# A change to a kernel

A Trainium2 kernel in raw Bass. Each change is traced through the code before it is run; then its result is given, and at the end why.

## The inputs

From the reference program:

~~~python
kernel_name = 'mk_perceiver_d2_seqx_r2_b53e89'
~~~

The reference program's inputs, by name, type and shape:

~~~text
x: float32 [32, 32, 512]
ctx_1024: float32 [32, 257, 512]
L0_attn_w_qkv: float32 [1536, 512]
L0_attn_w_proj: float32 [512, 512]
L0_attn_q_norm_w: float32 [32]
L0_attn_k_norm_w: float32 [32]
L0_ffn_gate_w: float32 [512, 32]
L0_ffn_gate_b: float32 [32]
L0_ffn_w1: float32 [32, 512, 2048]
L0_ffn_b1: float32 [32, 2048]
L0_ffn_w2: float32 [32, 2048, 512]
L0_ffn_b2: float32 [32, 512]
L1_xattn_Wq: float32 [512, 512]
L1_xattn_bq: float32 [512]
L1_xattn_Wk: float32 [512, 512]
L1_xattn_bk: float32 [512]
L1_xattn_Wv: float32 [512, 512]
L1_xattn_bv: float32 [512]
L1_xattn_Wo: float32 [512, 512]
L1_xattn_bo: float32 [512]
L1_attn_norm_g: float32 [512]
L1_attn_norm_b: float32 [512]
L1_attn_qw: float32 [512, 512]
L1_attn_kw: float32 [512, 512]
L1_attn_vw: float32 [512, 512]
L1_attn_ow: float32 [512, 512]
L1_attn_ob: float32 [512]
L1_attn_ffn_norm_g: float32 [512]
L1_attn_ffn_norm_b: float32 [512]
L1_attn_w1: float32 [1024, 512]
L1_attn_b1: float32 [1024]
L1_attn_w2: float32 [512, 1024]
L1_attn_b2: float32 [512]
L1_ffn_w_freq_real: float32 [512, 512]
L1_ffn_w_freq_imag: float32 [512, 512]
L1_ffn_bias: float32 [512]
~~~

## The kernel

This version passes the check below. Parts that the changes do not touch are left out, as marked.

~~~python
import numpy as np
from contextlib import ExitStack
import concourse.bass as bass
from concourse import mybir
B, T, D = 32, 32, 512
S = 257
P = 128
NT = B * T // P
HD = D // 2 + 1
NB = P // T
H, DH = 16, 32
HG, HQ = 4, 4
KD = D // P
SC = 128
SJ = 3
SL = S - 2 * SC
E, F = 32, 2048
CAP = 77
CAPP = 96
ST = 3
FT = F // P
F2 = 2 * D
FT2 = F2 // P
BIGROW = 4096.0
LN_EPS, RMS_EPS, GN_EPS = 1e-5, 1e-6, 1e-5
fp32 = mybir.dt.float32
u32 = mybir.dt.uint32
ALU = mybir.AluOpType
ACT = mybir.ActivationFunctionType
AX = mybir.AxisListType
class Steps:
    def __init__(self, eng, sem):
        self.eng, self.sem, self.base, self.per, self.i, self.k = eng, sem, 0, 0, None, 0
    def loop(self, i, per, first):
        self.base += self.k - first * per
        self.i, self.per, self.k = i, per, 0
    def leave(self, end):
        assert self.k == self.per, f"the loop's turn has {self.k} steps, not {self.per}"
        self.base += end * self.per
        self.i, self.k = None, 0
    def step(self, ins):
        ins.then_inc(self.sem, 1)
        self.k += 1
        at = self.base + self.k
        self.eng.wait_ge(self.sem, at if self.i is None else self.i * self.per + at)
def run(stage):
    for _ in stage:
        pass
def interleave(order, **stages):
    for key in order:
        if key in stages:
            next(stages[key], None)
    for key, stage in stages.items():
        for _ in stage:
            raise AssertionError(f"a piece of {key} is left")
def perceiver_kernel(nc, x, ctx, ctxT, wqkv0T, wproj0T, qkw, qkw_sw, cosT, sinS, gate_w, gate_b,
# ... lines 57 to 60 left out
    HB = 4
    with ExitStack() as st:
        def sem(name):
            return st.enter_context(nc.semaphore(name))
        WORDS = 53160
        arena = st.enter_context(nc.sbuf_tensor("arena", [P, WORDS], fp32))
        ps = st.enter_context(nc.psum_tensor("ps", [P, 8, 512], fp32))
        uidx = st.enter_context(nc.sbuf_tensor("uidx", [P, 2, 2, NT], u32))
        def view(off, *dims):
            n = int(np.prod(dims))
            assert off + n <= WORDS, (off, dims)
            a = arena[:, off:off + n]
            if len(dims) == 2:
                a = a.rearrange("p (a b) -> p a b", a=dims[0])
            if len(dims) == 3:
                a = a.rearrange("p (a b c) -> p a b c", a=dims[0], b=dims[1])
            if len(dims) == 4:
                a = a.rearrange("p (a b c d) -> p a b c d", a=dims[0], b=dims[1], c=dims[2])
            return a
        class Region:
            def __init__(self, off, size):
                self.at, self.end = off, off + size
            def take(self, *dims):
                n = int(np.prod(dims))
                assert self.at + n <= self.end, (dims, self.at + n - self.end)
                self.at += n
                return view(self.at - n, *dims)
        keep = Region(0, WORDS)
# ... lines 89 to 91 left out
        id_sb, tri_sb, ones_sb, gones_sb = (keep.take(P) for _ in range(4))
# ... lines 93 to 99 left out
        mv, stats, rstd, veps = keep.take(2), keep.take(6), keep.take(1), keep.take(1)
        half_sb = keep.take(2 * H)
        xn, xnT = keep.take(D), keep.take(KD, P)
        fold_sb = keep.take(T)
        RW = KD * F
        ring_off = [[keep.at + (2 * a + b) * RW for b in range(2)] for a in range(2)]
        w1_sb = [view(ring_off[s][0], KD, F) for s in range(2)]
        w2_sb = [view(ring_off[s][1], FT, D) for s in range(2)]
# ... lines 108 to 115 left out
        CW, SW = rA.take(2, DH), rA.take(2, DH)
        cos_sb, sin_sb, qkw_sb, qkws_sb = rA.take(DH), rA.take(DH), rA.take(2, DH), rA.take(2, DH)
        W = Region(work_off, work_size)
# ... lines 119 to 137 left out
        W = Region(work_off, work_size)
# ... lines 139 to 142 left out
        W = Region(work_off, work_size)
        h0, xe0, xe1, h1 = W.take(ST, HB, HB * T), W.take(D), W.take(D), W.take(ST, HB, HB * T)
        hT, xe_sb = [h0, h1], [xe0, xe1]
        b2_sb, xeT, y_sb = [], [], []
        for _ in range(2):
            b2_sb.append(W.take(D))
            xeT.append(W.take(KD, CAPP))
            y_sb.append(W.take(D))
        rH = Region(NT * D, NT * D)
        h_sb, yp_sb = rH.take(ST, D), rH.take(ST, D)
        yg = view(ring_off[1][0], 2 * NT, D)
        rC = Region(ring_off[0][0], RW)
        WkT_sb, WvT_sb, WqT_sb, WoT_sb = (rC.take(KD, D) for _ in range(4))
# ... lines 156 to 159 left out
        W = Region(work_off, work_size)
# ... lines 161 to 176 left out
        clast, clastT, vlast_all = rC.take(D), rC.take(KD, B), rC.take(D)
        mxc, nmx, smc, rsc = (rC.take(HG) for _ in range(4))
        oTc = rC.take(D)
        NL = HQ * NB
# ... lines 181 to 203 left out
            "pr_sub", "pr_exp", "oh_rdy", "cnt_ps", "idx_rdy", "scattered"))
        w1_in, w2_in, b2_in, xe_in, y_stored = ([sem(f"{n}{s}") for s in range(2)] for n in (
            "w1_in", "w2_in", "b2_in", "xe_in", "y_stored"))
        xeT_ps, xeT_rdy, h_ps, h_out, hT_ps, hb_rdy, hT_rdy, y_ps, yp_out, fold_ps, y_rdy, fold_set = (sem(n) for n in (
            "xeT_ps", "xeT_rdy", "h_ps", "h_out", "hT_ps", "hb_rdy", "hT_rdy", "y_ps", "yp_out", "fold_ps", "y_rdy",
            "fold_set"))
        b1_ps = sem("b1_ps")
        gathered, gathered0, moe_added, wK_in, wF_in = (sem(n) for n in ("gathered", "gathered0", "moe_added", "wK_in", "wF_in"))
        ctxc_in = [sem(f"ctxc_in{s}") for s in range(2)]
# ... lines 213 to 215 left out
        clast_in, clT_ps, clT_rdy, vlast_ps, vlast_rdy, vlast_out, vlast_in, vlast_zero, last_ps, lastX_rdy = (
            sem(n) for n in ("clast_in", "clT_ps", "clT_rdy", "vlast_ps", "vlast_rdy", "vlast_out", "vlast_in",
                             "vlast_zero", "last_ps", "lastX_rdy"))
# ... lines 219 to 225 left out
        SCALE = DH ** -0.5
        N_CONST = 7
        WA, WK, WC, WF = 6, 3, 16, 2
        q4 = [slice(32 * q, 32 * q + 32) for q in range(4)]
        PLAN_A = "gzawgawgzgagzaga"
        PLAN_C = ("ct" "cct" "cct" "cc"
                  "ct" "ccth" "ccth" "cth" "c"
                  "ct" "cct" "cct" "ct" "c"
                  "ct" "cct" "ccc" "ct")
        NV = 2
        NXT = 2 * KD + 1
        def v_before(i, b): return NV * (NB * i + b)
        def v_after(i, b): return NV * (NB * i + (b + 1))
        def bS(q): return q
        def bV(n): return n
        def bT(j): return (2, 3)[j]
        def bK(m): return m
        bLast = 1
        bPV = 4
        def rows(ap):
            return ap.rearrange("(k p) n -> p k n", p=P)
        def wait(eng, s, value):
            if not (isinstance(value, int) and value <= 0):
                eng.wait_ge(s, value)
        def first_at(eng, i, tile, s, value):
            if isinstance(i, int) and i == tile:
                eng.wait_ge(s, value)
# ... lines 253 to 265 left out
        def phase_c(eng, head, cross, tail, my, per, after_head=None):
            run(head(0))
            if after_head is not None:
                after_head()
            interleave(PLAN_C, c=cross(0, True), h=head(1))
            with eng.Fori(1, NT - 1) as i:
                if my is not None:
                    my.loop(i, per, 1)
                interleave(PLAN_C, c=cross(i, True), t=tail(i - 1), h=head(i + 1))
            if my is not None:
                my.leave(NT - 1)
            interleave(PLAN_C, c=cross(NT - 1, False), t=tail(NT - 2))
            run(tail(NT - 1))
        block = st.enter_context(nc.Block())
        @block.sync
        def _(sp):
            sp.dma_start(x_sb[:, 0, :], x[0:P, :]).then_inc(x0_in, 16)
            sp.dma_start(id_sb, ident).then_inc(id_in, 16)
            def load_ctxT(i):
                sp.dma_start(ctxT_sb.rearrange("p b k s -> p b (k s)"),
                             ctxT[bass.ts(i, NB)].rearrange("b k p s -> b (k p) s").rearrange(
                                 "b (p k) s -> p b (k s)", k=KD)).then_inc(ctxT_in, 16)
            def load_ctx(i):
                sp.dma_start(ctx_sb.rearrange("p b j d -> p b (j d)"),
                             ctx[bass.ts(i, NB), 0:2 * SC, :].rearrange("b (p j) d -> p b (j d)", j=2)
                             ).then_inc(ctx_in, 16)
                sp.dma_start(ctxL_sb[0:SL, :, :], ctx[bass.ts(i, NB), 2 * SC:S, :].rearrange("b s d -> s b d")
                             ).then_inc(ctx_in, 16)
# ... lines 294 to 300 left out
            def next_ctx(i):
                sp.wait_ge(x1_ps, i)
                load_ctxT(i)
                sp.wait_ge(gated_ps, i)
                load_ctx(i)
# ... lines 306 to 311 left out
            for e in range(0, E, 4):
                sp.dma_start(xe_dram[e * CAP:(e + 4) * CAP, :].rearrange("(e c) d -> c e d", c=CAP),
                             zeros[0:CAP, :, :]).then_inc(xe_zeroed, 16)
            with sp.Fori(2, NT) as i:
                next_ctx(i)
# ... lines 317 to 319 left out
            def load_w1(e, s):
                wait(sp, h_ps, ST * (e - 1))
                sp.dma_start(w1_sb[s], rows(w1[e])).then_inc(w1_in[s], 16)
            def load_w2(e, s):
                wait(sp, y_ps, ST * (e - 1))
                sp.dma_start(w2_sb[s].rearrange("p (n c) d -> p n (c d)", n=HB),
                             w2[e].rearrange("(n p c) d -> p n (c d)", n=HB, c=HB)).then_inc(w2_in[s], 16)
            def load_rows(e, s):
                wait(sp, xeT_ps, e - 1)
                sp.dma_start(xe_sb[s][0:CAP, :], xe_dram[bass.ts(e, CAP), :]).then_inc(xe_in[s], 16)
            sp.wait_ge(gate_ps, NT)
            load_w1(0, 0)
# ... lines 332 to 343 left out
            def load_c(sm, *pairs):
                for dst, src in pairs:
                    sp.dma_start(dst, src).then_inc(sm, 16)
            sp.wait_ge(h_ps, ST * (E - 1))
            load_c(wK_in, (WkT_sb, rows(WkT)), (bk_sb, bk), (bq_sb, bq))
            load_c(wC_in, (WvT_sb, rows(WvT)), (WqT_sb, rows(WqT)), (WoT_sb, rows(WoT)))
            sp.wait_ge(y_ps, ST * (E - 1))
            load_c(wC_in, (wqkv1_sb, rows(wqkv1T)), (ow_sb, rows(owT)))
            def load_ctxc(bb, s):
                sp.dma_start(ctxT_c[:, :, s * S:(s + 1) * S],
                             ctxT[bb].rearrange("k p s -> p k s")).then_inc(ctxc_in[s], 16)
            load_ctxc(0, 0)
            for s in range(2):
                sp.wait_ge(y_stored[s], 16 * (E // 2))
            sp.dma_start(clast[0:B, :], ctx[:, S - 1:S, :].rearrange("b s d -> b (s d)")).then_inc(clast_in, 16)
            load_ctxc(1, 1)
            load_c(wC_in, (bv_sb, bv.partition_broadcast(P)), (bo_sb, bo.partition_broadcast(P)),
# ... lines 361 to 365 left out
            def load_vlast(i):
                rows4 = xe_dram[bass.ts(i, NB), :].rearrange("b (g q d) -> b g q d", g=HG, q=HQ)
                for q in range(HQ):
                    sp.dma_start(vlast_c[q * NB:(q + 1) * NB, :, q4[q]], rows4[:, :, q, :]).then_inc(vlast_in, 16)
            sp.wait_ge(vlast_rdy, 1)
            sp.dma_start(xe_dram[0:B, :], vlast_all[0:B, :]).then_inc(vlast_out, 16)
# ... lines 372 to 374 left out
            def tile_c(i, more):
                for b in range(2, NB):
                    sp.wait_ge(v_ps, v_after(i, b - 2))
                    load_ctxc(NB * i + b, b % 2)
                if more:
                    for b in range(2):
                        sp.wait_ge(v_ps, v_after(i, b + 2))
                        load_ctxc(NB * i + (NB + b), b)
                    sp.wait_ge(pv_ps, i + 1)
                    load_vlast(i + 1)
            def store(i):
                sp.wait_ge(out_rdy, i + 1)
                sp.dma_start(out[bass.ts(i, P), :], x_sb[:, bass.ds(i, 1), :].rearrange("p a d -> p (a d)")
                             ).then_inc(stored, 16)
# ... lines 389 to 397 left out
        def _(pool):
            pool.memset(zeros, 0.0).then_inc(zeros_set, 1)
            pool.memset(half_sb, -0.5).then_inc(half_set, 1)
            pool.wait_ge(half_set, 1)
            def root(src, dst, ready, value, done):
                pool.wait_ge(ready, value)
                pool.tensor_tensor(dst, src, half_sb[:, 0:src.shape[-1]], ALU.pow).then_inc(done, 1)
            def norm_root(a, n):
                root(veps, rstd, ln_stats[a], n + 1, ln_rstd[a])
            def gated(i):
                norm_root(0, i)
                yield
                yield
                yield
                yield
                norm_root(1, i)
                yield
                yield
            def scored(i):
                yield
                root(ms, rs, ms_rdy, i + 1, rs_rdy)
                yield
                yield
                yield
                yield
            def attended(i):
                yield
                yield
                norm_root(2, i)
                yield
            def routed(i):
                yield
                yield
            phase_a(pool, gated, scored, attended, routed, iter(()), None, None)
            pool.wait_ge(idx_rdy, 2)
            pool.wait_ge(xe_zeroed, 16 * (E // 4))
            for i in range(NT):
                for k in range(2):
                    pool.indirect_dma_start(
                        out=xe_dram, out_offset=bass.IndirectOffsetOnAxis(ap=uidx[:, 0, k, i:i + 1], axis=0),
                        in_=xhat[:, i, :], in_offset=None, bounds_check=E * CAP - 1, oob_is_err=False
                    ).then_inc(scattered, 16)
            def load_b2(e, s):
                pool.dma_start(b2_sb[s][0:CAP, :],
                               b2[bass.ts(e, 1), :].rearrange("a d -> (a d)").partition_broadcast(CAP)
                               ).then_inc(b2_in[s], 16)
            def store_y(e, s, more):
                pool.wait_ge(y_rdy, e + 1)
                pool.dma_start(y_dram[bass.ts(e, CAP), :], y_sb[s][0:CAP, :]).then_inc(y_stored[s], 16)
                if more:
                    load_b2(e + 2, s)
            for s in range(2):
# ... lines 450 to 453 left out
            for s in range(2):
                store_y(E - 2 + s, s, False)
            for s in range(2):
                pool.wait_ge(y_stored[s], 16 * (E // 2))
            for i in range(NT):
                for k in range(2):
                    pool.indirect_dma_start(
                        out=yg[:, 2 * i + k, :], out_offset=None, in_=y_dram,
                        in_offset=bass.IndirectOffsetOnAxis(ap=uidx[:, 1, k, i:i + 1], axis=0)
                    ).then_inc(gathered if i else gathered0, 16)
            def head(i):
                norm_root(0, NT + i)
                yield
                yield
                yield
            def cross(i, more):
                for _ in range(7 * NB):
                    yield
# ... lines 472 to 493 left out
        def _(act):
            def xT_out(a, n, bank, gain=None, shift=None, dst=xnT):
                act.wait_ge(xT_ps[a], n + 1)
                if gain is None:
                    act.activation(dst, ps[:, bank, :].rearrange("p (k t) -> p k t", k=KD), ACT.Copy
                                   ).then_inc(xT_rdy[a], 1)
                    return
                for k in range(KD):
                    ins = act.activation(dst[:, k, :], ps[:, bank, k * P:(k + 1) * P], ACT.Identity,
                                         bias=shift[:, k:k + 1], scale=gain[:, k:k + 1])
                    ins.then_inc(xT_rdy[a], 1)
            def spectral_chunk(m):
                for half in range(2):
                    n = 2 * m + half
                    act.wait_ge(at_ps, n + 1)
                    if n >= 2:
                        act.wait_ge(at_sb, 2 * (n - 1))
                    act.activation(tmpM[:, half, :], ps[:, 2 * half + 1, 0:HD], ACT.Copy).then_inc(at_tmp, 1)
            def spectral():
                spectral_chunk(0)
                yield
                spectral_chunk(1)
                yield
            def gated(i):
# ... lines 518 to 524 left out
                act.activation(hTA[0:SC, 0:2, :], ps[0:SC, 0, 0:2 * P].rearrange("p (j t) -> p j t", j=2), ACT.Copy
                               ).then_inc(hTA_rdy, 1)
                act.activation(hTA[0:SL, 2, :], ps[0:SL, 0, 2 * P:3 * P], ACT.Copy).then_inc(hTA_rdy, 1)
                yield
                yield
                xT_out(1, i, 3)
                yield
            def scored(i):
# ... lines 533 to 536 left out
                yield
                wait(act, oTA_ps, i)
                act.activation(vA, ps[:, 6, :], ACT.Copy).then_inc(vA_rdy, 1)
                yield
                act.wait_ge(qkT_ps, 2 * i + 1)
# ... lines 542 to 550 left out
            def attended(i):
                act.wait_ge(sA_rdy, i + 1)
                act.activation(pA, sA, ACT.Exp).then_inc(pA_rdy, 1)
                yield
                act.wait_ge(oTA_ps, i + 1)
                act.activation(oTA, ps[:, 7, :].rearrange("p (k t) -> p k t", k=KD), ACT.Copy).then_inc(oTA_rdy, 1)
                yield
                yield
            def routed(i):
                xT_out(2, i, 7)
                yield
                yield
# ... lines 563 to 577 left out
            def rows_out(e, s):
                act.wait_ge(xeT_ps, e + 1)
                act.activation(xeT[s][:, :, 0:CAP], ps[:, 7, 0:KD * CAP].rearrange("p (k c) -> p k c", k=KD),
                               ACT.Copy).then_inc(xeT_rdy, 1)
            def hidden_out(e):
                for t in range(ST):
                    act.wait_ge(h_ps, ST * e + (t + 1))
                    act.activation(h_sb[:, t, :], ps[:, t, :], ACT.Copy).then_inc(h_out, 1)
            def gelu_out(e, s):
                for t in range(ST):
                    act.wait_ge(hb_rdy, ST * e + (t + 1))
                    act.activation(hT[s][:, t], hT[s][:, t], ACT.Gelu).then_inc(hT_rdy, 1)
            rows_out(0, 0)
            with act.Fori(0, E // 2 - 1) as i:
# ... lines 592 to 600 left out
            def head(i):
                yield
                xT_out(0, NT + i, 6)
                yield
                yield
            def keys_out(bb):
                for m in range(KD):
                    act.wait_ge(k_ps, KD * bb + (m + 1))
                    act.activation(kT_c[:, m, :], ps[:, bK(m), 0:S], ACT.Identity,
                                   bias=bk_sb[:, m:m + 1], scale=1.0).then_inc(k_ev, 1)
                    if m == 1:
                        yield
            def cross(i, more):
                for b in range(NB):
# ... lines 615 to 622 left out
                    for j in range(2):
                        act.wait_ge(pt_ps, 2 * bb + (j + 1))
                        act.activation(PT_c[:, j, :], ps[:, bT(j), :], ACT.Copy).then_inc(pt_ev, 1)
                    yield
                    if b < NB - 1 or more:
# ... lines 628 to 631 left out
                    if b == NB - 1:
                        act.wait_ge(pv_ps, i + 1)
                        act.activation(oTc, ps[:, bPV, :], ACT.Copy).then_inc(oT_c, 1)
                    yield
            def tail(i):
# ... lines 637 to 641 left out
                for a in range(2):
                    act.activation(qk1[:, a, :], ps[:, 6 + a, :], ACT.Square, accum_out=ssq[:, a:a + 1]
                                   ).then_inc(ssq_rdy, 1)
                act.activation(v1, ps[:, 5, :], ACT.Copy).then_inc(v1_rdy, 1)
                act.wait_ge(nrm_rdy, i + 1)
                act.activation(qk1[:, 0, :], ps[:, 6, :], ACT.Copy, scale=nrm[:, 0:1]).then_inc(q1_rdy, 1)
                yield
                act.wait_ge(qkT1_ps, i + 1)
# ... lines 650 to 657 left out
                act.wait_ge(oT1_ps, i + 1)
                act.activation(oT1, ps[:, 7, :], ACT.Copy).then_inc(oT1_rdy, 1)
                yield
                yield
# ... lines 662 to 672 left out
                yield
                yield
            act.wait_ge(wK_in, 16 * WK)
            act.wait_ge(y_ps, ST * E)
            run(keys_out(0))
            act.wait_ge(clT_ps, 1)
            act.activation(clastT, ps[:, 5, 0:KD * B].rearrange("p (k b) -> p k b", k=KD), ACT.Copy).then_inc(clT_rdy, 1)
            act.wait_ge(wC_in, 16 * WC)
            phase_c(act, head, cross, tail, None, None)
        @block.vector
        def _(dve):
            my = Steps(dve, dve_step)
            TT, TS, STT = dve.tensor_tensor, dve.tensor_scalar, dve.scalar_tensor_tensor
            def bc(ap, *shape):
                return ap.broadcast_to(list(shape))
            def layer_norm(a, src, dst, n, done=None):
                dve.drain()
                dve.bn_stats(stats, src)
                dve.drain()
                my.step(dve.bn_aggr(mv, stats))
                TS(veps, mv[:, 1:2], LN_EPS, None, ALU.add).then_inc(ln_stats[a], 1)
                dve.wait_ge(ln_rstd[a], n + 1)
                ins = TS(dst, src, mv[:, 0:1], rstd, ALU.subtract, ALU.mult)
                if done is None:
                    my.step(ins)
                else:
                    ins.then_inc(done, 1)
            my.step(dve.memset(PTb, 0.0))
            dve.memset(Kbd, 0.0).then_inc(bd_zero, 1)
            def tile_of(a, i):
                if isinstance(i, int):
                    return a[:, i, :]
                return a[:, bass.ds(i, 1), :].rearrange("p a d -> p (a d)")
# ... lines 706 to 746 left out
            def attended(i):
# ... lines 748 to 759 left out
                for b in range(NB):
                    dve.tensor_copy(PTb[q4[b], :, q4[b]], pT[q4[b]]).then_inc(PTb_rdy, 1)
                yield
                yield
# ... lines 764 to 768 left out
            def routed(i):
                yield
                dve.wait_ge(gate_ps, i + 1)
                TT(tile_of(lg, i), ps[:, 7, 0:E], gb_sb, ALU.add).then_inc(lg_rdy, 1)
                yield
            def mirrored(dst, plain, other, done):
                scale = 1.0 if done is at_sb else 1.0 / D
                STT(dst[:, 0:HD], plain[:, 0:HD], scale, other[:, 0:HD], ALU.mult, ALU.add).then_inc(done, 1)
                STT(dst[:, HD:D], plain[:, HD - 2:0:-1], scale, other[:, HD - 2:0:-1],
                    ALU.mult, ALU.subtract).then_inc(done, 1)
            def spectral_chunk(m):
                dve.wait_ge(at_tmp, 2 * m + 1)
                mirrored(ATr[:, m, :], ps[:, 0, :], tmpM[:, 0, :], at_sb)
                dve.wait_ge(at_tmp, 2 * m + 2)
                STT(ATi[:, m, 0:HD], tmpM[:, 1, :], -1.0, ps[:, 2, 0:HD], ALU.mult, ALU.add).then_inc(at_sb, 1)
                STT(ATi[:, m, HD:D], tmpM[:, 1, HD - 2:0:-1], -1.0, ps[:, 2, HD - 2:0:-1],
                    ALU.mult, ALU.subtract).then_inc(at_sb, 1)
            def spectral():
                spectral_chunk(0)
                yield
                spectral_chunk(1)
                yield
# ... lines 791 to 794 left out
            def over_e(v):
                return bc(v.unsqueeze(2), P, NT, E)
# ... lines 797 to 819 left out
            for s in range(2):
                ins = dve.memset(xeT[s], 0.0)
            ins.then_inc(pads_zero, 1)
            step(TT(fold_sb, id_sb[:, q4[0]], id_sb[:, q4[1]], ALU.add))
            step(TT(fold_sb, fold_sb, id_sb[:, q4[2]], ALU.add))
            TT(fold_sb, fold_sb, id_sb[:, q4[3]], ALU.add).then_inc(fold_set, 1)
            dve.wait_ge(cnt_ps, 2)
            tot = ps[:, 5, 0:NT * E].rearrange("p (i e) -> p i e", e=E)
            for i in range(1, NT):
# ... lines 829 to 846 left out
                mirrored(M_sb[:, m, :], ps[:, 2 * (m % 2), :], tmpM[:, m % 2, :], m_sb)
            dve.wait_ge(b1_ps, 1)
            step(dve.tensor_copy(b1_sb.rearrange("p e f -> p (e f)"), ps[:, 6, :]))
            def parts_out(e, t):
                dve.wait_ge(y_ps, ST * e + (t + 1))
                dve.tensor_copy(yp_sb[:, t, :], ps[:, ST + t, :]).then_inc(yp_out, 1)
            def biased(e, s):
                b = b1_cen[:, :, e, :] if isinstance(e, int) else (
                    b1_cen[:, :, bass.ds(e, 1), :].rearrange("p c a n -> p (c a) n"))
                for t in range(ST):
                    dve.wait_ge(hT_ps, ST * e + (t + 1))
                    TT(hT[s][:, t].rearrange("p c (n u) -> p c n u", n=HB),
                       ps[:, t, :].rearrange("p (c n u) -> p c n u", c=HB, n=HB),
                       bc(b.unsqueeze(3), P, HB, HB, T), ALU.add).then_inc(hb_rdy, 1)
            def result_out(e, s, i):
                dve.wait_ge(fold_ps, e + 1)
                dve.wait_ge(b2_in[s], 16 * i + 16)
                wait(dve, y_stored[s], 16 * i)
                TT(y_sb[s][0:CAP, :], ps[0:CAP, 6, :], b2_sb[s][0:CAP, :], ALU.add).then_inc(y_rdy, 1)
            def expert(e, s, i):
                first = isinstance(e, int) and e == 0
                if not first:
                    if not (isinstance(e, int) and e == 1):
                        result_out(e - 2, s, i - 1)
                    parts_out(e - 1, 0)
                    parts_out(e - 1, 1)
                biased(e, s)
                if not first:
                    parts_out(e - 1, 2)
            for s in range(2):
                expert(s, s, 0)
            with dve.Fori(1, E // 2) as i:
                for s in range(2):
                    expert(2 * i + s, s, i)
            result_out(E - 2, 0, E // 2 - 1)
            for t in range(ST):
                parts_out(E - 1, t)
            result_out(E - 1, 1, E // 2 - 1)
            dve.wait_ge(y_ps, ST * E)
            for s in range(2):
                dve.wait_ge(y_stored[s], 16 * (E // 2))
            step(dve.memset(PTd, 0.0))
            dve.memset(vlast_c, 0.0).then_inc(vlast_zero, 1)
            step(dve.memset(zero_c[0:1, :], 0.0))
            step(dve.reduce_sum(same_b[0:NL, :], id_sb[0:NL, 0:NL].rearrange("p (q b) -> p b q", q=HQ), AX.X))
            def add_experts(i):
                for k in range(2):
                    ins = STT(x_sb[:, i, :], yg[:, 2 * i + k, :], wts[:, k, i:i + 1], x_sb[:, i, :],
                              ALU.mult, ALU.add)
                    ins.then_inc(moe_added, 1)
                    dve.wait_ge(moe_added, 2 * i + k + 1)
            dve.wait_ge(gathered0, 32)
            add_experts(0)
            def group_sums(src):
                step(TT(t1, src, src, ALU.mult))
                step(dve.reduce_sum(gs[:, 0:H], src.rearrange("p (g c) -> p g c", g=H), AX.X))
                dve.reduce_sum(gs[:, H:2 * H], t1.rearrange("p (g c) -> p g c", g=H), AX.X).then_inc(gs_rdy, 1)
            def group_norm(src, n, bank):
                dve.wait_ge(gst_ps, n + 1)
                step(dve.tensor_copy(gm, ps[:, bank, 0:H]))
                step(TT(g2, gm, gm, ALU.mult))
                step(TT(gvar, ps[:, bank, H:2 * H], g2, ALU.subtract))
                TS(gvar, gvar, 0.0, GN_EPS, ALU.max, ALU.add).then_inc(gv_rdy, 1)
                step(TT(t1.rearrange("p (g c) -> p g c", g=H), src.rearrange("p (g c) -> p g c", g=H),
                        bc(gm.unsqueeze(2), P, H, DH), ALU.subtract))
                dve.wait_ge(grs_rdy, n + 1)
                TT(xn.rearrange("p (g c) -> p g c", g=H), t1.rearrange("p (g c) -> p g c", g=H),
                   bc(grs.unsqueeze(2), P, H, DH), ALU.mult).then_inc(xn_rdy[1], 1)
            def head(i):
                layer_norm(0, tile_of(x_sb, i), xn, NT + i, xn_rdy[0])
                yield
                yield
                dve.wait_ge(q_ps, i + 1)
                step(TT(qT_n, ps[:, 6, :].rearrange("p (k t) -> p k t", k=KD), bc(bq_sb.unsqueeze(2), P, KD, P),
                        ALU.add))
                yield
            def queries():
                dve.tensor_copy(qT_c, qT_n).then_inc(Qbd_rdy, 1)
            def cross(i, more):
                for b in range(NB):
# ... lines 927 to 932 left out
                    step(dve.reciprocal(rsc, smc))
                    TT(last_p[:, :, b:b + 1], P_c[:, :, S - 1:S], rsc.unsqueeze(2), ALU.mult).then_inc(pn_rdy, 1)
                    for g in range(HG):
                        TS(P_c[:, g, 0:2 * P], P_c[:, g, 0:2 * P], rsc[:, g:g + 1], None, ALU.mult
# ... lines 937 to 944 left out
                    if b == NB - 1:
                        dve.wait_ge(last_ps, i + 1)
                        TT(lastX_c[0:NL].rearrange("p g (b t) -> p g b t", b=NB),
                           bc(ps[0:NL, bLast, 0:P].rearrange("p (g t) -> p g t", g=HG).unsqueeze(2), NL, HG, NB, T),
                           bc(same_b[0:NL].unsqueeze(1).unsqueeze(3), NL, HG, NB, T), ALU.mult).then_inc(lastX_rdy, 1)
                    yield
                    yield
                    yield
                    yield
            def decayed(i):
                dve.wait_ge(st_ps, i + 1)
                for b in range(NB):
                    STT(PTd[q4[b], :, q4[b]], ps[q4[b], 5, :].rearrange("p (h t) -> p h t", h=H), SCALE,
                        decay_sb[q4[b]], ALU.mult, ALU.mult).then_inc(PTd_rdy, 1)
# ... lines 959 to 998 left out
            def other_tiles():
                queries()
                dve.wait_ge(gathered, 32 * (NT - 1))
                for i in range(1, NT):
                    add_experts(i)
                dve.wait_ge(wC_in, 16 * WC)
# ... lines 1005 to 1009 left out
        def _(pe):
            def group(dst, pairs, last=None):
                for n, (lhsT, rhs) in enumerate(pairs):
                    ins = pe.matmul(dst, lhsT, rhs, start=(n == 0), stop=(n == len(pairs) - 1))
                if last is not None:
                    ins.then_inc(last, 1)
            def chunk(k):
                return slice(k * P, (k + 1) * P)
            def transposes(a, src, n, bank):
                pe.wait_ge(xn_rdy[a], n + 1)
                for k in range(KD):
                    ins = pe.transpose(ps[:, bank, chunk(k)], src[:, chunk(k)], id_sb)
                ins.then_inc(xT_ps[a], 1)
            def product(bank, pairs, last=None):
                group(ps[:, bank, 0:HD], [(a[:, k, cs], f[:, k, :]) for a, cs, f in pairs for k in range(KD)], last)
            def spectral_chunk(m):
                for half, (f0, f1) in enumerate(((C_sb, S_sb), (S_sb, C_sb))):
                    n = 2 * m + half
                    if n >= 2:
                        pe.wait_ge(at_sb, 2 * (n - 1))
                    product(2 * half, [(Wr_sb, chunk(m), f0)])
                    product(2 * half + 1, [(Wi_sb, chunk(m), f1)], at_ps)
            def spectral():
                pe.wait_ge(dft_in, 16 * 4)
                spectral_chunk(0)
                yield
                spectral_chunk(1)
                yield
# ... lines 1038 to 1098 left out
            def attended(i):
                yield
                pe.wait_ge(PTb_rdy, NB * i + NB)
                pe.wait_ge(vA_rdy, i + 1)
                wait(pe, lg_rdy, i)
                for g in range(HG):
                    for q in range(HQ):
# ... lines 1106 to 1113 left out
            def routed(i):
                first_at(pe, i, 0, consts_in, 16 * N_CONST)
                transposes(2, xn, i, 7)
                yield
                pe.wait_ge(xT_rdy[2], i + 1)
                group(ps[:, 7, 0:E], [(xnT[:, k, :], gw_sb[:, k, :]) for k in range(KD)], gate_ps)
                yield
# ... lines 1121 to 1124 left out
            for n, m in enumerate((tri_sb, ones_sb)):
                pe.matmul(ps[:, 4 + n, 0:NT * E], m, ohs, start=True, stop=True).then_inc(cnt_ps, 1)
            spectral_chunk(3)
            pe.wait_ge(b1_in, 16)
# ... lines 1129 to 1141 left out
            def rows_in(e, s, i):
                pe.wait_ge(xe_in[s], 16 * i + 16)
                for k in range(KD):
                    ins = pe.transpose(ps[:, 7, k * CAP:(k + 1) * CAP], xe_sb[s][0:CAP, chunk(k)],
                                       id_sb[0:CAP, 0:CAP])
                ins.then_inc(xeT_ps, 1)
            def hidden(e, s, i, t):
                if t == 0:
                    pe.wait_ge(xeT_rdy, e + 1)
                    pe.wait_ge(w1_in[s], 16 * i + 16)
                wait(pe, hb_rdy, ST * e + (t + 1 - ST))
                for k in range(KD):
                    for n in range(HB):
                        ins = pe.matmul(ps[q4[n], t, :], xeT[s][:, k, q4[t]], w1_sb[s][:, k, n * D:(n + 1) * D],
                                        start=(k == 0), stop=(k == KD - 1))
                ins.then_inc(h_ps, 1)
            def turned(e):
                for t in range(ST):
                    pe.wait_ge(h_out, ST * e + (t + 1))
                    for c in range(HB):
                        ins = pe.transpose(ps[:, t, chunk(c)], h_sb[:, t, c:D:HB], id_sb)
                    ins.then_inc(hT_ps, 1)
            def result(e, s, i, t):
                if t == 0:
                    pe.wait_ge(w2_in[s], 16 * i + 16)
                pe.wait_ge(hT_rdy, ST * e + (t + 1))
                wait(pe, yp_out, ST * e + (t + 1 - ST))
                for c in range(HB):
                    for n in range(HB):
                        ins = pe.matmul(ps[q4[n], ST + t, :], hT[s][:, t, c, q4[n]], w2_sb[s][:, n * HB + c, :],
                                        start=(c == 0), stop=(c == HB - 1))
                ins.then_inc(y_ps, 1)
            def folded(e):
                pe.wait_ge(yp_out, ST * e + ST)
                wait(pe, y_rdy, e)
                for t in range(ST):
                    ins = pe.matmul(ps[q4[t], 6, :], fold_sb, yp_sb[:, t, :], start=True, stop=True)
                ins.then_inc(fold_ps, 1)
            def expert(e, s, i, last=False):
                first, second = (isinstance(e, int) and e == n for n in range(2))
                ip = i if s == 1 else i - 1
                hidden(e, s, i, 0)
                if not (first or second):
                    folded(e - 2)
                hidden(e, s, i, 1)
                hidden(e, s, i, 2)
                if not first:
                    result(e - 1, 1 - s, ip, 0)
                if not last:
                    rows_in(e + 1, 1 - s, ip + 1)
                if not first:
                    result(e - 1, 1 - s, ip, 1)
                turned(e)
                if not first:
                    result(e - 1, 1 - s, ip, 2)
            rows_in(0, 0, 0)
            pe.wait_ge(fold_set, 1)
            for s in range(2):
                expert(s, s, 0)
            with pe.Fori(1, E // 2 - 1) as i:
                for s in range(2):
                    expert(2 * i + s, s, i)
            expert(E - 2, 0, E // 2 - 1)
            expert(E - 1, 1, E // 2 - 1, True)
            result(E - 1, 1, E // 2 - 1, 0)
            folded(E - 2)
            for t in range(1, ST):
                result(E - 1, 1, E // 2 - 1, t)
            folded(E - 1)
            def head(i):
                yield
                transposes(0, xn, NT + i, 6)
                yield
                pe.wait_ge(xT_rdy[0], NT + i + 1)
                for m in range(KD):
                    group(ps[:, 6, chunk(m)], [(WqT_sb[:, k, chunk(m)], xnT[:, k, :]) for k in range(KD)],
                          q_ps if m == KD - 1 else None)
                yield
            def keys(i, b, before):
                pe.wait_ge(ctxc_in[b % 2], 32 * i + 16 * (b // 2 + 1))
                for m in range(KD):
                    if before is not None:
                        ib, bp = before
                        if m < 2:
                            pe.wait_ge(v_ev, v_before(ib, bp) + (m + 1))
                            if m == bLast and bp == NB - 1:
                                pe.wait_ge(lastX_rdy, ib + 1)
                        else:
                            pe.wait_ge(pt_ev, 2 * (NB * ib + bp) + (m - 1))
                    group(ps[:, bK(m), 0:S],
                          [(WkT_sb[:, k, chunk(m)], ctxT_c[:, k, (b % 2) * S:(b % 2 + 1) * S]) for k in range(KD)],
                          k_ps)
                    if m == 1:
                        yield
# ... lines 1236 to 1299 left out
            def group_sums(n, bank):
                pe.wait_ge(gs_rdy, n + 1)
                pe.matmul(ps[:, bank, 0:2 * H], gones_sb, gs, start=True, stop=True).then_inc(gst_ps, 1)
            def tail(i):
                pe.wait_ge(oT_c, i + 1)
# ... lines 1305 to 1363 left out
            run(keys(0, 0, None))
            pe.wait_ge(clast_in, 16)
            for k in range(KD):
                ins = pe.transpose(ps[:, 5, k * B:(k + 1) * B], clast[0:B, chunk(k)], id_sb[0:B, 0:B])
            ins.then_inc(clT_ps, 1)
            pe.wait_ge(wC_in, 16 * WC)
            pe.wait_ge(clT_rdy, 1)
            pe.wait_ge(y_rdy, E)
            group(ps[0:B, 6, :], [(clastT[:, k, :], WvT_sb[:, k, :]) for k in range(KD)], vlast_ps)
            phase_c(pe, head, cross, tail, None, None)
def constants():
# ... lines 1375 to 1385 left out
    c["causal"] = np.tile(np.where(t[None, :] <= t[:, None], 0.0, -1e30).astype(np.float32), (NB, 1))
    c["iotad"] = np.tile((E - np.arange(E)).astype(np.float32), (P, 1))
# ... lines 1388 to 1390 left out
    c["cosT"] = np.tile(np.concatenate([cos, cos], 1), (NB, 1))
    c["sinS"] = np.tile(np.concatenate([-sin, sin], 1), (NB, 1))
# ... lines 1393 to 1397 left out
    c["decay"] = np.tile(dec, (NB, 1, 1))
    return c
def columns(v):
    return v.reshape(-1, P).T
def kernel(**inputs):
# ... lines 1403 to 1429 left out
    for name, v in laid.items():
        v = np.ascontiguousarray(v)
        arrays[f"in_{name}"] = v
        aps[name] = nc.dram_tensor(f"in_{name}", v.shape, mybir.dt.from_np(v.dtype), kind="ExternalInput").ap()
    aps["out"] = nc.dram_tensor("out_0", (B * T, D), fp32, kind="ExternalOutput").ap()
    aps["xe_dram"] = nc.dram_tensor("xe_rows", (E * CAP, D), fp32).ap()
    aps["y_dram"] = nc.dram_tensor("y_rows", (E * CAP, D), fp32).ap()
# ... lines 1437 to 1440 left out
~~~

## The check

Each version is built for the chip and then run in the instruction-level simulator with its race detector on. The run must end, and the outputs must be finite and agree with the reference within bounds. A version can fail by a data race, a semaphore race, a deadlock, NaN or inf, wrong values, a read of memory that it has not written, or a refusal by the build. The simulator fills memory that was never written with NaN and refuses most reads of bytes that still belong to an earlier tile. The race detector takes semaphore waits and drains, with what follows from them, as order. Queue order serves between TensorE's matmuls and transposes, except in the row-tile case below; on another engine it does not order a compute instruction's write after an earlier compute instruction's read, whatever the distance. It also counts as data races, when nothing orders them, two engines on one PSUM bank and 32-partition quadrant, reads included; two matmuls from different row tiles of one tiling mode into one bank and quadrant; and two Pool instructions in which different Q7 cores both read or both write the same 16 partitions, the cores being counted from each operand's start partition. A wait on an engine's compute instruction covers its earlier compute instructions. Most reads of SBUF or PSUM bytes last written under another tensor's name are refused, padding included.

## Change 1, to the kernel above

~~~diff
--- before.py
+++ after.py
@@ -100,7 +100,6 @@
         mv, stats, rstd, veps = keep.take(2), keep.take(6), keep.take(1), keep.take(1)
         half_sb = keep.take(2 * H)
         xn, xnT = keep.take(D), keep.take(KD, P)
-        fold_sb = keep.take(T)
         RW = KD * F
         ring_off = [[keep.at + (2 * a + b) * RW for b in range(2)] for a in range(2)]
         w1_sb = [view(ring_off[s][0], KD, F) for s in range(2)]
@@ -145,11 +144,11 @@
         hT, xe_sb = [h0, h1], [xe0, xe1]
         b2_sb, xeT, y_sb = [], [], []
         for _ in range(2):
-            b2_sb.append(W.take(D))
+            b2_sb.append(W.take(P))
             xeT.append(W.take(KD, CAPP))
-            y_sb.append(W.take(D))
+            y_sb.append(W.take(ST, P))
         rH = Region(NT * D, NT * D)
-        h_sb, yp_sb = rH.take(ST, D), rH.take(ST, D)
+        h_sb = rH.take(ST, D)
         yg = view(ring_off[1][0], 2 * NT, D)
         rC = Region(ring_off[0][0], RW)
         WkT_sb, WvT_sb, WqT_sb, WoT_sb = (rC.take(KD, D) for _ in range(4))
@@ -204,9 +203,8 @@
             "pr_sub", "pr_exp", "oh_rdy", "cnt_ps", "idx_rdy", "scattered"))
         w1_in, w2_in, b2_in, xe_in, y_stored = ([sem(f"{n}{s}") for s in range(2)] for n in (
             "w1_in", "w2_in", "b2_in", "xe_in", "y_stored"))
-        xeT_ps, xeT_rdy, h_ps, h_out, hT_ps, hb_rdy, hT_rdy, y_ps, yp_out, fold_ps, y_rdy, fold_set = (sem(n) for n in (
-            "xeT_ps", "xeT_rdy", "h_ps", "h_out", "hT_ps", "hb_rdy", "hT_rdy", "y_ps", "yp_out", "fold_ps", "y_rdy",
-            "fold_set"))
+        xeT_ps, xeT_rdy, h_ps, h_out, hT_ps, hb_rdy, hT_rdy, y_ps, y_rdy = (sem(n) for n in (
+            "xeT_ps", "xeT_rdy", "h_ps", "h_out", "hT_ps", "hb_rdy", "hT_rdy", "y_ps", "y_rdy"))
         b1_ps = sem("b1_ps")
         gathered, gathered0, moe_added, wK_in, wF_in = (sem(n) for n in ("gathered", "gathered0", "moe_added", "wK_in", "wF_in"))
         ctxc_in = [sem(f"ctxc_in{s}") for s in range(2)]
@@ -233,9 +231,11 @@
                   "ct" "cct" "cct" "ct" "c"
                   "ct" "cct" "ccc" "ct")
         NV = 2
+        BD, YD = 16 * HB, 16 * 2 * HB
         NXT = 2 * KD + 1
         def v_before(i, b): return NV * (NB * i + b)
         def v_after(i, b): return NV * (NB * i + (b + 1))
+        def bY(s): return ST + s
         def bS(q): return q
         def bV(n): return n
         def bT(j): return (2, 3)[j]
@@ -321,7 +321,7 @@
                 wait(sp, h_ps, ST * (e - 1))
                 sp.dma_start(w1_sb[s], rows(w1[e])).then_inc(w1_in[s], 16)
             def load_w2(e, s):
-                wait(sp, y_ps, ST * (e - 1))
+                wait(sp, y_ps, e - 1)
                 sp.dma_start(w2_sb[s].rearrange("p (n c) d -> p n (c d)", n=HB),
                              w2[e].rearrange("(n p c) d -> p n (c d)", n=HB, c=HB)).then_inc(w2_in[s], 16)
             def load_rows(e, s):
@@ -347,14 +347,14 @@
             sp.wait_ge(h_ps, ST * (E - 1))
             load_c(wK_in, (WkT_sb, rows(WkT)), (bk_sb, bk), (bq_sb, bq))
             load_c(wC_in, (WvT_sb, rows(WvT)), (WqT_sb, rows(WqT)), (WoT_sb, rows(WoT)))
-            sp.wait_ge(y_ps, ST * (E - 1))
+            sp.wait_ge(y_ps, E - 1)
             load_c(wC_in, (wqkv1_sb, rows(wqkv1T)), (ow_sb, rows(owT)))
             def load_ctxc(bb, s):
                 sp.dma_start(ctxT_c[:, :, s * S:(s + 1) * S],
                              ctxT[bb].rearrange("k p s -> p k s")).then_inc(ctxc_in[s], 16)
             load_ctxc(0, 0)
             for s in range(2):
-                sp.wait_ge(y_stored[s], 16 * (E // 2))
+                sp.wait_ge(y_stored[s], YD * (E // 2))
             sp.dma_start(clast[0:B, :], ctx[:, S - 1:S, :].rearrange("b s d -> b (s d)")).then_inc(clast_in, 16)
             load_ctxc(1, 1)
             load_c(wC_in, (bv_sb, bv.partition_broadcast(P)), (bo_sb, bo.partition_broadcast(P)),
@@ -438,12 +438,19 @@
                         in_=xhat[:, i, :], in_offset=None, bounds_check=E * CAP - 1, oob_is_err=False
                     ).then_inc(scattered, 16)
             def load_b2(e, s):
-                pool.dma_start(b2_sb[s][0:CAP, :],
-                               b2[bass.ts(e, 1), :].rearrange("a d -> (a d)").partition_broadcast(CAP)
-                               ).then_inc(b2_in[s], 16)
+                for q in range(HB):
+                    pool.dma_start(b2_sb[s][q4[q], :],
+                                   b2[bass.ts(e, 1), q * P:(q + 1) * P].rearrange("a d -> (a d)").partition_broadcast(T)
+                                   ).then_inc(b2_in[s], 16)
             def store_y(e, s, more):
                 pool.wait_ge(y_rdy, e + 1)
-                pool.dma_start(y_dram[bass.ts(e, CAP), :], y_sb[s][0:CAP, :]).then_inc(y_stored[s], 16)
+                rows_e = y_dram[bass.ts(e, CAP), :]
+                for q in range(HB):
+                    dq = slice(q * P, (q + 1) * P)
+                    pool.dma_start(rows_e[0:2 * T, dq].rearrange("(t k) d -> k t d", k=T), y_sb[s][q4[q], 0:2, :]
+                                   ).then_inc(y_stored[s], 16)
+                    pool.dma_start(rows_e[2 * T:CAP, dq], y_sb[s][q * T:q * T + (CAP - 2 * T), 2, :]
+                                   ).then_inc(y_stored[s], 16)
                 if more:
                     load_b2(e + 2, s)
             for s in range(2):
@@ -454,7 +461,7 @@
             for s in range(2):
                 store_y(E - 2 + s, s, False)
             for s in range(2):
-                pool.wait_ge(y_stored[s], 16 * (E // 2))
+                pool.wait_ge(y_stored[s], YD * (E // 2))
             for i in range(NT):
                 for k in range(2):
                     pool.indirect_dma_start(
@@ -582,7 +589,8 @@
             def hidden_out(e):
                 for t in range(ST):
                     act.wait_ge(h_ps, ST * e + (t + 1))
-                    act.activation(h_sb[:, t, :], ps[:, t, :], ACT.Copy).then_inc(h_out, 1)
+                    act.activation(h_sb[:, t, :].rearrange("p (c f) -> p c f", c=HB),
+                                   ps[:, t, :].rearrange("p (f c) -> p c f", c=HB), ACT.Copy).then_inc(h_out, 1)
             def gelu_out(e, s):
                 for t in range(ST):
                     act.wait_ge(hb_rdy, ST * e + (t + 1))
@@ -673,7 +681,7 @@
                 yield
                 yield
             act.wait_ge(wK_in, 16 * WK)
-            act.wait_ge(y_ps, ST * E)
+            act.wait_ge(y_ps, E)
             run(keys_out(0))
             act.wait_ge(clT_ps, 1)
             act.activation(clastT, ps[:, 5, 0:KD * B].rearrange("p (k b) -> p k b", k=KD), ACT.Copy).then_inc(clT_rdy, 1)
@@ -820,9 +828,6 @@
             for s in range(2):
                 ins = dve.memset(xeT[s], 0.0)
             ins.then_inc(pads_zero, 1)
-            step(TT(fold_sb, id_sb[:, q4[0]], id_sb[:, q4[1]], ALU.add))
-            step(TT(fold_sb, fold_sb, id_sb[:, q4[2]], ALU.add))
-            TT(fold_sb, fold_sb, id_sb[:, q4[3]], ALU.add).then_inc(fold_set, 1)
             dve.wait_ge(cnt_ps, 2)
             tot = ps[:, 5, 0:NT * E].rearrange("p (i e) -> p i e", e=E)
             for i in range(1, NT):
@@ -847,9 +852,6 @@
                 mirrored(M_sb[:, m, :], ps[:, 2 * (m % 2), :], tmpM[:, m % 2, :], m_sb)
             dve.wait_ge(b1_ps, 1)
             step(dve.tensor_copy(b1_sb.rearrange("p e f -> p (e f)"), ps[:, 6, :]))
-            def parts_out(e, t):
-                dve.wait_ge(y_ps, ST * e + (t + 1))
-                dve.tensor_copy(yp_sb[:, t, :], ps[:, ST + t, :]).then_inc(yp_out, 1)
             def biased(e, s):
                 b = b1_cen[:, :, e, :] if isinstance(e, int) else (
                     b1_cen[:, :, bass.ds(e, 1), :].rearrange("p c a n -> p (c a) n"))
@@ -859,32 +861,24 @@
                        ps[:, t, :].rearrange("p (c n u) -> p c n u", c=HB, n=HB),
                        bc(b.unsqueeze(3), P, HB, HB, T), ALU.add).then_inc(hb_rdy, 1)
             def result_out(e, s, i):
-                dve.wait_ge(fold_ps, e + 1)
-                dve.wait_ge(b2_in[s], 16 * i + 16)
-                wait(dve, y_stored[s], 16 * i)
-                TT(y_sb[s][0:CAP, :], ps[0:CAP, 6, :], b2_sb[s][0:CAP, :], ALU.add).then_inc(y_rdy, 1)
+                dve.wait_ge(y_ps, e + 1)
+                dve.wait_ge(b2_in[s], BD * i + BD)
+                wait(dve, y_stored[s], YD * i)
+                TT(y_sb[s], ps[:, bY(s), 0:ST * P].rearrange("p (t d) -> p t d", t=ST),
+                   bc(b2_sb[s].unsqueeze(1), P, ST, P), ALU.add).then_inc(y_rdy, 1)
             def expert(e, s, i):
                 first = isinstance(e, int) and e == 0
-                if not first:
-                    if not (isinstance(e, int) and e == 1):
-                        result_out(e - 2, s, i - 1)
-                    parts_out(e - 1, 0)
-                    parts_out(e - 1, 1)
                 biased(e, s)
                 if not first:
-                    parts_out(e - 1, 2)
+                    result_out(e - 1, 1 - s, i if s == 1 else i - 1)
             for s in range(2):
                 expert(s, s, 0)
             with dve.Fori(1, E // 2) as i:
                 for s in range(2):
                     expert(2 * i + s, s, i)
-            result_out(E - 2, 0, E // 2 - 1)
-            for t in range(ST):
-                parts_out(E - 1, t)
             result_out(E - 1, 1, E // 2 - 1)
-            dve.wait_ge(y_ps, ST * E)
             for s in range(2):
-                dve.wait_ge(y_stored[s], 16 * (E // 2))
+                dve.wait_ge(y_stored[s], YD * (E // 2))
             step(dve.memset(PTd, 0.0))
             dve.memset(vlast_c, 0.0).then_inc(vlast_zero, 1)
             step(dve.memset(zero_c[0:1, :], 0.0))
@@ -1159,30 +1153,26 @@
                 for t in range(ST):
                     pe.wait_ge(h_out, ST * e + (t + 1))
                     for c in range(HB):
-                        ins = pe.transpose(ps[:, t, chunk(c)], h_sb[:, t, c:D:HB], id_sb)
+                        ins = pe.transpose(ps[:, t, chunk(c)], h_sb[:, t, chunk(c)], id_sb)
                     ins.then_inc(hT_ps, 1)
             def result(e, s, i, t):
                 if t == 0:
                     pe.wait_ge(w2_in[s], 16 * i + 16)
                 pe.wait_ge(hT_rdy, ST * e + (t + 1))
-                wait(pe, yp_out, ST * e + (t + 1 - ST))
-                for c in range(HB):
-                    for n in range(HB):
-                        ins = pe.matmul(ps[q4[n], ST + t, :], hT[s][:, t, c, q4[n]], w2_sb[s][:, n * HB + c, :],
-                                        start=(c == 0), stop=(c == HB - 1))
-                ins.then_inc(y_ps, 1)
-            def folded(e):
-                pe.wait_ge(yp_out, ST * e + ST)
-                wait(pe, y_rdy, e)
-                for t in range(ST):
-                    ins = pe.matmul(ps[q4[t], 6, :], fold_sb, yp_sb[:, t, :], start=True, stop=True)
-                ins.then_inc(fold_ps, 1)
+                if t == 0:
+                    wait(pe, y_rdy, e - 1)
+                for n in range(HB):
+                    for c in range(HB):
+                        for q in range(HB):
+                            ins = pe.matmul(ps[q4[q], bY(s), chunk(t)], hT[s][:, t, c, q4[n]],
+                                            w2_sb[s][:, n * HB + c, chunk(q)],
+                                            start=(n == 0 and c == 0), stop=(n == HB - 1 and c == HB - 1))
+                if t == ST - 1:
+                    ins.then_inc(y_ps, 1)
             def expert(e, s, i, last=False):
-                first, second = (isinstance(e, int) and e == n for n in range(2))
+                first = isinstance(e, int) and e == 0
                 ip = i if s == 1 else i - 1
                 hidden(e, s, i, 0)
-                if not (first or second):
-                    folded(e - 2)
                 hidden(e, s, i, 1)
                 hidden(e, s, i, 2)
                 if not first:
@@ -1195,7 +1185,6 @@
                 if not first:
                     result(e - 1, 1 - s, ip, 2)
             rows_in(0, 0, 0)
-            pe.wait_ge(fold_set, 1)
             for s in range(2):
                 expert(s, s, 0)
             with pe.Fori(1, E // 2 - 1) as i:
@@ -1203,11 +1192,8 @@
                     expert(2 * i + s, s, i)
             expert(E - 2, 0, E // 2 - 1)
             expert(E - 1, 1, E // 2 - 1, True)
-            result(E - 1, 1, E // 2 - 1, 0)
-            folded(E - 2)
-            for t in range(1, ST):
+            for t in range(ST):
                 result(E - 1, 1, E // 2 - 1, t)
-            folded(E - 1)
             def head(i):
                 yield
                 transposes(0, xn, NT + i, 6)
~~~

### Trace

1. The hunks in order:
 - `fold_sb` goes, so later `keep` offsets drop 32 words.
 - `b2_sb` becomes [P,128], `y_sb` [P,3,128]; `yp_sb` goes.
 - `yp_out`, `fold_ps`, `fold_set` go.
 - New: `BD` = 64, `YD` = 128, `bY(s)` = 3 or 4.
 - SP waits on `y_ps` are rescaled to one count per expert; waits on `y_stored` use `YD`.
 - Pool: `load_b2` is four DMAs, `store_y` eight.
 - ACT: `hidden_out` writes a permuted `h_sb`; the final wait is `y_ps` ≥ E.
 - DVE: the fold setup and `parts_out` go; `result_out` reads bank `bY(s)` and follows `biased` one expert later.
 - PE: `turned` reads contiguous chunks; `result` accumulates all of n and c into bank 3 or 4; `folded` goes, with its `yp_out` and `y_rdy` waits.

2. Layout of the hidden tile. `hidden` puts feature n*512+col of token tok at partition 32n+tok. `hidden_out` sets h_sb[p, c*128+f] = ps[p, 4f+c], the same elements as the old `c:D:HB`. After the transpose, hT[f, t, c, 32n+tok] holds feature n*512+4f+c, and `w2_sb[:, n*HB+c, :]` holds row n*512+4p+c. The contraction matches.

3. Output layout. `ps[q4[q], bY(s), chunk(t)]` gets 32 tokens × 128 dims of `chunk(q)`, summed over 16 pairs (n,c). That is 384 columns, inside one bank. Does `start` for t=1 harm t=0? The Trainium skill's PSUM page says the flag clears bits over the bank × quadrant, not data; t=0 is already complete, and nothing later accumulates onto it. The four q groups sit in different quadrants, so their interleaving is independent. All have K=128, hence one row tile.

4. DVE operand legality. `TT(y_sb[s], ps[...], bc(b2_sb[s]...))` has one PSUM input and writes fp32 to SBUF. `b2_sb` is filled on all 128 partitions by four DMAs of 32 rows, each with its own 128 columns. All 384 output columns are written by matmuls; the pad tokens 77..95 come from zeroed `xeT`. No unwritten byte is read.

5. Stores. The first DMA per q moves y_sb[32q.., 0:2, :] to rows t*32+k, 64 rows; the second moves 13 rows, 77−64. Eight DMAs × 16 = 128 = `YD`. Four loads × 16 = 64 = `BD`. For slot 0: expert 0 waits b2_in ≥ 64; expert 2 waits ≥ 128 and y_stored ≥ 128; expert 30 waits b2_in ≥ 1024 and y_stored ≥ 1920. The next slot's stores follow `y_rdy`, which follows the full earlier count, so partial increments cannot meet the wait. `load_b2(e+2)` follows y_rdy ≥ e+1, hence after the read of `b2_sb`.

6. Deadlock? PE expert(e): hidden(e), result(e−1,0), rows_in, result(e−1,1), turned(e), result(e−1,2). DVE: biased(e) needs turned(e), then result_out(e−1) needs y_ps ≥ e from result(e−1,2). result(e−1,0) needs y_rdy ≥ e−2, meaning result_out(e−3), which precedes biased(e−1) on DVE. For e=1 and 2 the values −1 and 0 are skipped or trivially met. E.g. e=16 needs y_rdy ≥ 14. No cycle appears. `load_w2(e)` waits y_ps ≥ e−1, i.e. result(e−2) done: right for its slot.

7. Steady-state bank reuse. Bank 3 is used by even experts, bank 4 by odd. result(e) waits y_rdy ≥ e−1, so result_out(0..e−2) is complete, the last reader of that bank. First use: result(0) waits hT_rdy ≥ 1, which follows `biased(0)` on DVE, behind the readers of banks 4 and 5 of `cnt_ps`. The loop is closed.

8. SBUF reuse in the loop. h_sb is rewritten by hidden_out(e+1) after h_ps, whose matmuls follow turned(e) on PE. hT[s] is rewritten by biased(e) after hT_ps, which follows result(e−2) in the TensorE queue. `dve.wait_ge(y_ps, ST * E)` was removed, yet result_out(31) waits y_ps ≥ 32, so nothing is lost there.

9. The end of the loop, with the waits that left with `folded`. Formerly `folded(E - 1)` waited `yp_out` ≥ ST*E, so every DVE read of banks 3, 4 and 5 was behind PE before the context keys began. What orders PE after the reads now?
 - result(31, t=0) waits y_rdy ≥ 30: result_out(0..29) only.
 - result(31, t=2) waits hT_rdy ≥ 96: the ACT gelu after biased(31), t=2.
 - DVE then runs result_out(30), after biased(31), reading `ps[:, bY(0), ...]`, bank 3, and then result_out(31), reading bank 4.

 So neither wait covers result_out(30).

10. PE's next writes. `run(keys(0, 0, None))` runs m = 0..3 and writes `ps[:, bK(m), 0:S]`, with `bK(m)` returning m, so m=3 writes bank 3 on all four quadrants. With `before` None no wait stands before each group. The only printed one is `ctxc_in[0]` ≥ 16. SP issues `load_ctxc(0, 0)` after y_ps ≥ 31 and before its `y_stored` waits; y_ps is PE's own count, so no DVE order comes through it. The weights arrive on `wK_in`, issued after h_ps ≥ 93, again PE's count. `pe.wait_ge(y_rdy, E)` exists, but after `keys`, before the bank 6 group. `clast_in`, which does follow all `y_stored`, also comes after `keys`.

11. Could another path order it? ACT's `keys_out(0)` waits wK_in and y_ps ≥ 32, then k_ps; it too reads bank 3 without a wait on `y_rdy`. Lines 1305 to 1363, partly before `run(keys(...))`, are left out and the diff does not touch them; the old kernel needed no `y_rdy` there, since `folded` emptied bank 3's readers and the printed `y_rdy` wait guarded bank 6. In time, result_out(30) may finish during result(31), but b2 or store delays could hold it, and the detector goes by order, not by distance.

12. Remaining reuse at the tail. Bank 4 is next used as `bPV`, after `y_rdy` ≥ E. Bank 5 takes the clast transposes, and no expert uses it now. Banks 0..2 were last read by biased(31), covered by hT_rdy ≥ 96. The new W extents end before the old ones. Only bank 3 is open.

13. Forecast: layout, counts and loop waits hold. The fault is the missing order between DVE's result_out(30) read of bank 3 and PE's keys m=3 write there (with ACT's read of that bank as a second unordered pair). A data race is expected, short of an unseen wait.

Verdict before the run: it fails with a data race (chance of passing: 10 in 100).

### Result

The version failed with a data race.

~~~text
PsumBankConflict: PSUM bank conflict (core 0): PE WRITE(ps) and the earlier DVE READ(ps) both use PSUM bank 3, partitions 0-31, and nothing orders them: the earlier instruction is DVE instruction #482 and engine PE is only synchronized with DVE instructions through #481.
Prior Instruction I-1995 : DVE TensorTensor wait:S[y_stored0]>=R[DVE_tmp_1992] out=[dt.float32@arena_set+50210:[[53160, 128], [1, 384]]] in=[dt.float32@ps_set+1536:[[4096, 128], [1, 384]], dt.float32@arena_set+49698:[[53160, 128], [0, 3], [1, 128]]] op=AluOpType.add  update:S[y_rdy]++1
Current Instruction I-5209 :  PE Matmult out=[dt.float32@ps_set+1536:[[4096, 128], [1, 257]]] in=[dt.float32@arena_set+45602:[[53160, 128], [1, 257]], dt.float32@arena_set+13218:[[53160, 128], [1, 128]]] start_tensor_calc=True stop_tensor_calc=False tile_size=(128, 128) tile_position=(0, 0) 
~~~

## Trying a fix

Steps 9 and 10 found it. DVE #482, waiting on `y_stored0`, is slot 0's last `result_out(30)`, reading bank 3; I-5209 is the m=3 matmul of `keys(0, 0, None)`. PE knows DVE only through #481. The existing `y_rdy` wait must precede the keys.

~~~diff
--- before.py
+++ after.py
@@ -1348,4 +1348,5 @@
                 yield
             pe.wait_ge(wK_in, 16 * WK)
+            pe.wait_ge(y_rdy, E)
             run(keys(0, 0, None))
             pe.wait_ge(clast_in, 16)
@@ -1355,5 +1356,4 @@
             pe.wait_ge(wC_in, 16 * WC)
             pe.wait_ge(clT_rdy, 1)
-            pe.wait_ge(y_rdy, E)
             group(ps[0:B, 6, :], [(clastT[:, k, :], WvT_sb[:, k, :]) for k in range(KD)], vlast_ps)
             phase_c(pe, head, cross, tail, None, None)
~~~

With `y_rdy` at E, both last DVE reads of banks 3 and 4 precede the keys, and ACT's bank 3 read follows through `k_ps`. Bank 6 stays covered. No cycle arises: `result_out(31)` needs only finished PE work, the bias loads and earlier stores. The remaining risk is a fault later in phase C, hidden so far, or in left-out lines that relied on the old offsets. Chance of passing: 89 in 100.

The patched version passed the check.

The pass confirms that the moved `y_rdy` wait orders the pair and that the check finds no later fault; the patched version was not run on a chip. It cures the race with more order than needed: `result_out(30)` is covered by `y_rdy` ≥ E - 1, so "must precede the keys" is too strong. The overlap of m=0 to 2 with both last results is given up. A wait for E - 1 before the m=3 group, with the old wait kept, is another place; it was not run.

## Why change 1 failed

The rule is the check's, and the Trainium skill's PSUM page gives the same: two engines on one bank and quadrant need an order. Before the change, `folded(E - 1)` waited `yp_out` ≥ 96 and so protected the same `keys` lines. A chip can be harmed: by that page, overlapping accesses raise `PSUM_COLLISION` and a read can return wrong data. How often the two meet on a chip was not measured.

The trace in hindsight. Steps 9 and 10 decided it: `y_rdy` ≥ 30, `hT_rdy` ≥ 96 and `h_ps` ≥ 93 recount correctly. Step 11 rested partly on left-out lines around `run(keys(0, 0, None))`; the message settles that no unseen wait orders the pair. Step 13's second pair, ACT's `keys_out` read of bank 3 against `result_out(30)`, was not reported by itself; in the patched version it is ordered through `k_ps`. Step 7 names, at `result(0)`, readers of banks 4 and 5; earlier ACT reads of bank 3 are covered by the same `hT_rdy` wait, which comes from ACT.

To carry over. When a change removes a stage whose waits also drained PSUM readers at a loop's end, list the last reads of each bank and find the wait that now stands before the next phase's first write to that bank.
